# A change to a kernel

A Trainium2 kernel in Tile. Each change is traced through the code before it is run; then its result is given, and at the end why.

## The inputs

From the reference program:

~~~python
kernel_name = 'mk_conv_preact_d2_conv_nchw64_e1c7c7'
def setup_inputs(seed: int = 0):
    np.random.seed(seed)
    _w = jnp.asarray
    def _rec_inputs():
        import jax
        import jax.numpy as jnp
        _gk = jax.random.key(seed)
        x = -0.0006537 + 1.001 * jax.random.normal(jax.random.fold_in(_gk, 1), (4, 64, 96, 96), jnp.float32)
        return x
    x = _rec_inputs()
    def _L0_conv_setup():
        import jax, jax.numpy as jnp
        import numpy as np
        key = jax.random.key(seed)
        ks = jax.random.split(key, 10)
        B, C, H, W = (4, 64, 96, 96)
        C8 = C // 8
        R = C // 16
        s = 0.05
        return {'x': jax.random.normal(ks[0], (B, C, H, W), dtype=jnp.float32), 'wq': jax.random.normal(ks[1], (C8, C), dtype=jnp.float32) * s, 'bq': jnp.zeros((C8,), dtype=jnp.float32), 'wk': jax.random.normal(ks[2], (C8, C), dtype=jnp.float32) * s, 'bk': jnp.zeros((C8,), dtype=jnp.float32), 'wv': jax.random.normal(ks[3], (C, C), dtype=jnp.float32) * s, 'bv': jnp.zeros((C,), dtype=jnp.float32), 'ca_w1': jax.random.normal(ks[4], (R, C), dtype=jnp.float32) * s, 'ca_w2': jax.random.normal(ks[5], (C, R), dtype=jnp.float32) * s}
    _L0_conv_all = _L0_conv_setup()
    _L0_conv_in = {k: v for k, v in _L0_conv_all.items() if k in ('wq', 'bq', 'wk', 'bk', 'wv', 'bv', 'ca_w1', 'ca_w2', )}
    del _L0_conv_all
    def _L1_conv_setup():
        import jax, jax.numpy as jnp
        import numpy as np
        key = jax.random.key(seed)
        ks = jax.random.split(key, 5)
        B, C_in, C_out, H, W, k = (16, 64, 64, 256, 256, 16)
        scale = 1.0 / (C_in * C_out)
        return {'u': jax.random.normal(ks[0], (B, C_in, H, W), dtype=jnp.float32), 'W_pos_re': scale * jax.random.normal(ks[1], (C_in, C_out, k, k), dtype=jnp.float32), 'W_pos_im': scale * jax.random.normal(ks[2], (C_in, C_out, k, k), dtype=jnp.float32), 'W_neg_re': scale * jax.random.normal(ks[3], (C_in, C_out, k, k), dtype=jnp.float32), 'W_neg_im': scale * jax.random.normal(ks[4], (C_in, C_out, k, k), dtype=jnp.float32)}
    _L1_conv_all = _L1_conv_setup()
    _L1_conv_in = {k: v for k, v in _L1_conv_all.items() if k in ('W_pos_re', 'W_pos_im', 'W_neg_re', 'W_neg_im', )}
    del _L1_conv_all
    return {
        "x": x,
        "L0_conv_wq": _L0_conv_in["wq"],
        "L0_conv_bq": _L0_conv_in["bq"],
        "L0_conv_wk": _L0_conv_in["wk"],
        "L0_conv_bk": _L0_conv_in["bk"],
        "L0_conv_wv": _L0_conv_in["wv"],
        "L0_conv_bv": _L0_conv_in["bv"],
        "L0_conv_ca_w1": _L0_conv_in["ca_w1"],
        "L0_conv_ca_w2": _L0_conv_in["ca_w2"],
        "L1_conv_W_pos_re": _L1_conv_in["W_pos_re"],
        "L1_conv_W_pos_im": _L1_conv_in["W_pos_im"],
        "L1_conv_W_neg_re": _L1_conv_in["W_neg_re"],
        "L1_conv_W_neg_im": _L1_conv_in["W_neg_im"],
    }
~~~

## The kernel

This version passes the check below.

~~~python
from contextlib import ExitStack
import concourse.bass as bass
import concourse.tile as tile
from concourse import mybir
from concourse.masks import make_identity
from concourse._compat import with_exitstack
F32 = mybir.dt.float32
F32R = mybir.dt.float32r
AF = mybir.ActivationFunctionType
ALU = mybir.AluOpType
AX = mybir.AxisListType
PSUM = bass.MemoryType.PSUM
P = 128
B, C, H, W = 4, 64, 96, 96
N = H * W
NPAIR = B // 2
C8 = C // 8
R = C // 16
KW = 16
KH = 32
NB = 512
NBLK = N // NB
NCH = N // P
BURST = 6
PART = 3
WKH = 2
GN_EPS = 1e-5
@with_exitstack
def tile_kernel(ctx: ExitStack, tc: tile.TileContext, x, wqT, bq, wkT, bk, wvT, bv,
                w1T, w2T, spec, fw, fh, gh, gw, pairavg, low, out):
    nc = tc.nc
    xf = x.rearrange("b c h w -> (b c) (h w)")
    outf = out.rearrange("b c h w -> (b c) (h w)")
    const = ctx.enter_context(tc.tile_pool(name="const", bufs=1))
    xpool = ctx.enter_context(tc.tile_pool(name="xpool", bufs=1))
    small = ctx.enter_context(tc.tile_pool(name="small", bufs=2))
    xs = []
    for p in range(NPAIR):
        xt = xpool.tile([P, N], F32, tag=f"x{p}", name=f"x{p}")
        for s in range(4):
            cols = bass.ts(s, N // 4)
            nc.sync.dma_start(xt[:, cols], xf[bass.ts(p, P), cols])
        xs.append(xt)
    ident = const.tile([P, P], F32, tag="ident", name="ident")
    make_identity(nc, ident)
    pav = const.tile([P, P], F32, tag="pav", name="pav")
    nc.scalar.dma_start(pav, pairavg)
    nhalf = const.tile([P, 1], F32, tag="nhalf", name="nhalf")
    nc.vector.memset(nhalf, -0.5)
    def rep_weights(wT, bias, name):
        wt = const.tile([P, P], F32, tag=name, name=name)
        bt = const.tile([P, 1], F32, tag=name + "b", name=name + "b")
        nc.vector.memset(wt, 0.0)
        nc.vector.memset(bt, 0.0)
        for r in range(4):
            b = r % 2
            for g in range(4):
                o = 32 * r + 8 * g
                nc.scalar.dma_start(wt[b * C:(b + 1) * C, o:o + C8], wT)
                nc.scalar.dma_start(bt[o:o + C8, :], bias)
        return wt, bt
    wq_sb, bq_sb = rep_weights(wqT, bq, "wq")
    wk_sb, bk_sb = rep_weights(wkT, bk, "wk")
    low_sb = const.tile([P, 2], F32, tag="low", name="low_sb")
    nc.scalar.dma_start(low_sb, low)
    wv_sb = const.tile([P, P], F32, tag="wv", name="wv")
    w1_sb = const.tile([P, 2 * R], F32, tag="w1", name="w1")
    w2_sb = const.tile([2 * R, P], F32, tag="w2", name="w2")
    bv_sb = const.tile([P, 2, C], F32, tag="bv", name="bv")
    nc.vector.memset(wv_sb, 0.0)
    nc.vector.memset(w1_sb, 0.0)
    nc.vector.memset(w2_sb, 0.0)
    for b in range(2):
        nc.scalar.dma_start(wv_sb[b * C:(b + 1) * C, b * C:(b + 1) * C], wvT)
        nc.scalar.dma_start(w1_sb[b * C:(b + 1) * C, b * R:(b + 1) * R], w1T)
        nc.scalar.dma_start(w2_sb[b * R:(b + 1) * R, b * C:(b + 1) * C], w2T)
        nc.scalar.dma_start(bv_sb[:, b, :], bv.to_broadcast([P, C]))
    fw_sb = const.tile([W, 3 * KW], F32, tag="fw", name="fw_sb")
    fh_sb = const.tile([H, 2, 3 * KH], F32, tag="fh", name="fh_sb")
    gh_sb = const.tile([2 * KH, H], F32, tag="gh", name="gh_sb")
    gw_sb = const.tile([2 * KW, W], F32, tag="gw", name="gw_sb")
    nc.scalar.dma_start(fw_sb, fw)
    nc.scalar.dma_start(fh_sb, fh)
    nc.scalar.dma_start(gh_sb, gh)
    nc.scalar.dma_start(gw_sb, gw)
    turn = [0]
    def evacuate(dst, src):
        turn[0] ^= 1
        if turn[0]:
            nc.vector.tensor_copy(dst, src)
        else:
            nc.scalar.copy(dst, src)
    def bn(stats, xt, s):
        nc.vector.bn_stats(stats[:, s, :], xt[:, bass.ts(s, NB)])
    def group_stats(stats, pool, tag, name):
        mv = small.tile([P, 2], F32, tag="mv", name=f"mv_{name}")
        nc.vector.bn_aggr(mv, stats.rearrange("p s k -> p (s k)"))
        pm = pool.tile([P, NB], F32, tag=tag, name=f"pm_{name}")
        nc.tensor.matmul(pm[:, 0:1], pav, mv[:, 0:1], start=True, stop=True)
        mr = small.tile([P, 2], F32, tag="mr", name=f"mr_{name}")
        nc.vector.tensor_copy(mr[:, 0:1], pm[:, 0:1])
        d = small.tile([P, 1], F32, tag="d", name=f"d_{name}")
        nc.vector.tensor_tensor(d, mv[:, 0:1], mr[:, 0:1], ALU.subtract)
        t = small.tile([P, 1], F32, tag="t", name=f"t_{name}")
        nc.vector.scalar_tensor_tensor(t, d, d, mv[:, 1:2], ALU.mult, ALU.add)
        pv = pool.tile([P, NB], F32, tag=tag, name=f"pv_{name}")
        nc.tensor.matmul(pv[:, 0:1], pav, t, start=True, stop=True)
        ve = small.tile([P, 1], F32, tag="ve", name=f"ve_{name}")
        nc.vector.tensor_scalar(ve, pv[:, 0:1], GN_EPS, None, ALU.add)
        nc.gpsimd.tensor_tensor(mr[:, 1:2], ve, nhalf, ALU.pow)
        return mr
    def normalize(dst, src, mr):
        nc.vector.tensor_scalar(dst, src, mr[:, 0:1], mr[:, 1:2], ALU.subtract, ALU.mult)
    stats1 = []
    with tc.tile_pool(name="xn", bufs=1) as xnp, \
            tc.tile_pool(name="kv", bufs=1) as kvp, \
            tc.tile_pool(name="q", bufs=2) as qp, \
            tc.tile_pool(name="att", bufs=2) as attp, \
            tc.tile_pool(name="ps_s", bufs=1, space=PSUM) as ps_s, \
            tc.tile_pool(name="ps_a", bufs=2, space=PSUM) as ps_a:
        eb = [ps_s.tile([P, PART, NB], F32, tag=f"e{i}", name=f"e{i}") for i in range(2)]
        def halves(src, bias, name):
            u = qp.tile([P, NB], F32, tag="full", name=f"full_{name}")
            h = qp.tile([P, NB], F32R, tag="high", name=f"high_{name}")
            nc.vector.tensor_scalar(u, src, bias, None, ALU.add)
            nc.vector.tensor_copy(h, u)
            return u, h
        def low_or_high(dst, u, h, is_low):
            nc.vector.scalar_tensor_tensor(dst, h.bitcast(F32), is_low, u, ALU.mult, ALU.add)
        for p in range(NPAIR):
            xt = xs[p]
            stats = small.tile([P, NBLK, 6], F32, tag="stats", name=f"stats0_{p}")
            for s in range(NBLK):
                bn(stats, xt, s)
            mr = group_stats(stats, ps_a, "a", f"l0_{p}")
            xn = xnp.tile([P, N], F32, tag="xn", name=f"xn_{p}")
            kT = kvp.tile([P, NCH // 2, P], F32R, tag="kT", name=f"kT_{p}")
            vT = kvp.tile([P, NCH, P], F32, tag="vT", name=f"vT_{p}")
            for s in range(NBLK):
                cols = bass.ts(s, NB)
                normalize(xn[:, cols], xt[:, cols], mr)
                pp = eb[s % 2]
                nc.tensor.matmul(pp[:, 0, :], wk_sb, xn[:, cols], start=True, stop=True)
                for i in range(4):
                    j = 4 * s + i
                    nc.tensor.matmul(pp[:, 1, bass.ts(i, P)], xn[:, bass.ts(j, P)], wv_sb,
                                     start=True, stop=True)
                ku, kh = halves(pp[:, 0, :], bk_sb, f"k_{p}_{s}")
                for e in range(2):
                    rows = slice(64 * e, 64 * e + 64)
                    of_e = [t[rows, :].rearrange("p (a e m) -> p a e m", e=2, m=P)[:, :, e, :]
                            for t in (ku, kh)]
                    low_or_high(kT[rows, 2 * s:2 * s + 2, :], *of_e, low_sb[rows, 1:2])
                nc.vector.tensor_tensor(
                    vT[:, 4 * s:4 * s + 4, :],
                    pp[:, 1, :].rearrange("p (i m) -> p i m", m=P),
                    bv_sb.rearrange("p b c -> p (b c)").unsqueeze(1).to_broadcast([P, 4, P]),
                    ALU.add)
            sums = small.tile([P, NBLK], F32, tag="sums", name=f"sums_{p}")
            maxs = small.tile([P, NBLK], F32, tag="maxs", name=f"maxs_{p}")
            def project_q(n):
                pq = ps_a.tile([P, NB], F32, tag="a", name=f"pq_{p}_{n}")
                nc.tensor.matmul(pq, wq_sb, xn[:, bass.ts(n, NB)], start=True, stop=True)
                qu, qh = halves(pq, bq_sb, f"q_{p}_{n}")
                q = qp.tile([P, NB], F32R, tag="q", name=f"q_{p}_{n}")
                low_or_high(q, qu, qh, low_sb[:, 0:1])
                return q
            def energies(n, g, q):
                for i in range(BURST):
                    t = BURST * g + i
                    r = 32 * (t % 4)
                    nc.tensor.matmul(eb[i // PART][:, i % PART, :], kT[r:r + 32, t // 4, :],
                                     q[r:r + 32, :], start=True, stop=True)
                at = attp.tile([P, BURST, NB], F32, tag="att", name=f"at_{p}_{n}_{g}")
                for h in range(BURST // PART):
                    nc.scalar.activation(at[:, bass.ts(h, PART), :], eb[h], AF.Sigmoid)
                return at
            def values(acc, g, at):
                for i in range(BURST):
                    j, b = (BURST * g + i) // 2, i % 2
                    half = slice(b * C, (b + 1) * C)
                    nc.tensor.matmul(acc[half, :], vT[:, j, half], at[:, i, :],
                                     start=(j == 0), stop=(j == NCH - 1))
            bursts = 2 * NCH // BURST
            q = project_q(0)
            at = energies(0, 0, q)
            for n in range(NBLK):
                acc = ps_a.tile([P, NB], F32, tag="a", name=f"acc_{p}_{n}")
                for g in range(bursts):
                    nxt = None
                    if g + 1 < bursts:
                        nxt = energies(n, g + 1, q)
                    elif n + 1 < NBLK:
                        q = qn
                        nxt = energies(n + 1, 0, q)
                    values(acc, g, at)
                    at = nxt
                    if g == bursts - 4 and n + 1 < NBLK:
                        qn = project_q(n + 1)
                blk = xn[:, bass.ts(n, NB)]
                nc.vector.scalar_tensor_tensor(blk, acc, 1.0, blk, ALU.mult, ALU.add,
                                               accum_out=sums[:, n:n + 1])
                nc.vector.tensor_reduce(maxs[:, n:n + 1], blk, AX.X, ALU.max)
            f = small.tile([P, 2], F32, tag="f", name=f"f_{p}")
            tot = small.tile([P, 1], F32, tag="tot", name=f"tot_{p}")
            nc.vector.tensor_reduce(tot, sums, AX.X, ALU.add)
            nc.vector.tensor_scalar(f[:, 0:1], tot, 1.0 / N, None, ALU.mult)
            nc.vector.tensor_reduce(f[:, 1:2], maxs, AX.X, ALU.max)
            ph = ps_a.tile([P, NB], F32, tag="a", name=f"ph_{p}")
            nc.tensor.matmul(ph[:2 * R, 0:2], w1_sb, f, start=True, stop=True)
            hid = small.tile([2 * R, 2], F32, tag="hid", name=f"hid_{p}")
            nc.vector.tensor_scalar(hid, ph[:2 * R, 0:2], 0.0, None, ALU.max)
            pg = ps_a.tile([P, NB], F32, tag="a", name=f"pg_{p}")
            nc.tensor.matmul(pg[:, 0:2], w2_sb, hid, start=True, stop=True)
            gsum = small.tile([P, 1], F32, tag="gsum", name=f"gsum_{p}")
            nc.vector.tensor_reduce(gsum, pg[:, 0:2], AX.X, ALU.add)
            gate = small.tile([P, 1], F32, tag="gate", name=f"gate_{p}")
            nc.scalar.activation(gate, gsum, AF.Sigmoid)
            stats = const.tile([P, NBLK, 6], F32, tag=f"stats1_{p}", name=f"stats1_{p}")
            for s in range(NBLK):
                cols = bass.ts(s, NB)
                nc.vector.scalar_tensor_tensor(xt[:, cols], xn[:, cols], gate, xt[:, cols],
                                               ALU.mult, ALU.add)
                bn(stats, xt, s)
            stats1.append(stats)
    with tc.tile_pool(name="big", bufs=1) as big, \
            tc.tile_pool(name="wspec", bufs=3) as wp, \
            tc.tile_pool(name="strip", bufs=3) as sp, \
            tc.tile_pool(name="ps1", bufs=8, space=PSUM) as ps:
        def bank(name):
            return ps.tile([P, NB], F32, tag="b", name=name)
        u = big.tile([P, KH, KW, 3, B], F32, tag="u", name="u")
        for p in range(NPAIR):
            mr = group_stats(stats1[p], ps, "b", f"l1_{p}")
            xT = big.tile([W, H, P], F32, tag="t48", name=f"xT_{p}")
            for g in range(H // 4):
                strip = sp.tile([P, 4, W], F32, tag="strip", name=f"strip_{p}_{g}")
                normalize(strip.rearrange("p h w -> p (h w)"),
                          xs[p][:, bass.ts(g, 4 * W)], mr)
                pt = bank(f"pt_{p}_{g}")
                for i in range(4):
                    nc.tensor.transpose(pt[:W, bass.ts(i, P)], strip[:, i, :], ident)
                evacuate(xT[:, 4 * g:4 * g + 4, :],
                         pt[:W, :].rearrange("w (h m) -> w h m", m=P))
            a = big.tile([H, 2, KW, 3, C], F32, tag="t24", name=f"a_{p}")
            for g in range(P // 8):
                pa = bank(f"pa_{p}_{g}")
                for i in range(8):
                    nc.tensor.matmul(pa[:H, bass.ts(i, 3 * KW)], xT[:, :, 8 * g + i], fw_sb,
                                     start=True, stop=True)
                b, c0 = 8 * g // C, 8 * g % C
                evacuate(a[:, b, :, :, c0:c0 + 8].rearrange("h k s c -> h c s k"),
                         pa[:H, :8 * 3 * KW].rearrange("h (c s k) -> h c s k", s=3, k=KW))
            for b in range(2):
                for g in range(KW // 4):
                    pu = bank(f"pu_{p}_{b}_{g}")
                    for i in range(4):
                        kw = 4 * g + i
                        o = pu[:, bass.ts(i, 3 * KH)]
                        nc.tensor.matmul(
                            o, a[:, b, kw, 1:3, :].rearrange("h s c -> h (s c)"),
                            fh_sb[:, 0, :], start=True, stop=False)
                        nc.tensor.matmul(
                            o, a[:, b, kw, 0:2, :].rearrange("h s c -> h (s c)"),
                            fh_sb[:, 1, :], start=False, stop=True)
                    evacuate(
                        u[:, :, 4 * g:4 * g + 4, :, 2 * p + b].rearrange("q h k s -> q k s h"),
                        pu[:, :4 * 3 * KH].rearrange("q (k s h) -> q k s h", s=3, h=KH))
        v = big.tile([C, B, KW, 3, KH], F32, tag="t24", name="v")
        for g in range(KH // WKH):
            wt = wp.tile([P, WKH, KW, C], F32, tag="wt", name=f"wt_{g}")
            nc.sync.dma_start(wt.rearrange("q h k o -> q (h k o)"), spec[g])
            for i in range(WKH):
                kh = WKH * g + i
                pv = bank(f"pv_{kh}")
                for kw in range(KW):
                    nc.tensor.matmul(pv[:C, bass.ts(kw, 3 * B)], wt[:, i, kw, :],
                                     u[:, kh, kw, :, :].rearrange("q s b -> q (s b)"),
                                     start=True, stop=True)
                evacuate(v[:, :, :, :, kh].rearrange("o b k s -> o k s b"),
                         pv[:C, :KW * 3 * B].rearrange("o (k s b) -> o k s b", s=3, b=B))
        for p in range(NPAIR):
            vt = big.tile([2 * KH, 2, 2, KW, C], F32, tag="u", name=f"vt_{p}")
            for b in range(2):
                for e in range(2):
                    for g in range(KW // 8):
                        pt = bank(f"pvt_{p}_{b}_{e}_{g}")
                        for i in range(8):
                            nc.tensor.transpose(
                                pt[:2 * KH, bass.ts(i, C)],
                                v[:, 2 * p + b, 8 * g + i, 1 - e:3 - e, :]
                                .rearrange("o s h -> o (s h)"),
                                ident[:C, :C])
                        evacuate(vt[:, b, e, 8 * g:8 * g + 8, :],
                                 pt[:2 * KH, :].rearrange("q (k o) -> q k o", o=C))
            z = big.tile([2 * KW, H, P], F32, tag="t48", name=f"z_{p}")
            for g in range(P // 4):
                pz = bank(f"pz_{p}_{g}")
                for i in range(4):
                    b, o = (4 * g + i) // C, (4 * g + i) % C
                    nc.tensor.matmul(pz[:2 * KW, bass.ts(i, H)],
                                     vt[:, b, :, :, o].rearrange("q e k -> q (e k)"), gh_sb,
                                     start=True, stop=True)
                evacuate(z[:, :, 4 * g:4 * g + 4].rearrange("q h m -> q m h"),
                         pz[:2 * KW, :4 * H].rearrange("q (m h) -> q m h", h=H))
            for g in range(H // 4):
                py = bank(f"py_{p}_{g}")
                for i in range(4):
                    nc.tensor.matmul(py[:, bass.ts(i, W)], z[:, 4 * g + i, :], gw_sb,
                                     start=True, stop=True)
                cols = bass.ts(g, 4 * W)
                nc.vector.tensor_tensor(xs[p][:, cols], py[:, :4 * W], xs[p][:, cols], ALU.add)
                if g % 4 == 3:
                    cols = bass.ts(g // 4, 16 * W)
                    nc.sync.dma_start(outf[bass.ts(p, P), cols], xs[p][:, cols])
def _constants():
    import numpy as np
    kh = np.r_[0:KH // 2, H - KH // 2:H]
    kw = np.arange(KW)
    tw = 2 * np.pi * ((np.arange(W)[:, None] * kw) % W) / W
    th = 2 * np.pi * ((np.arange(H)[:, None] * kh) % H) / H
    cw, sw, ch, sh = np.cos(tw), np.sin(tw), np.cos(th), np.sin(th)
    ortho = 1.0 / np.sqrt(H * W)
    fw = np.concatenate([-sw, cw, sw], 1) * ortho
    fh = np.stack([np.concatenate([-sh, ch, sh], 1), np.concatenate([ch, sh, -ch], 1)], 1)
    gh = np.concatenate([ch.T, sh.T], 0)
    twice = np.where(kw == 0, 1.0, 2.0)[:, None] * ortho
    gw = np.concatenate([twice * cw.T, -twice * sw.T], 0)
    pairavg = np.kron(np.eye(P // 2), np.full((2, 2), 0.5))
    row = np.arange(P)
    low = -np.stack([row // 8 % 2, row // 16 % 2], 1)
    named = {"fw": fw, "fh": fh, "gh": gh, "gw": gw, "pairavg": pairavg, "low": low}
    return {k: np.ascontiguousarray(a, dtype=np.float32) for k, a in named.items()}
def kernel(**inputs):
    import numpy as np
    import concourse.bacc as bacc
    from concourse.bass_utils import run_bass_kernel_spmd
    given = {k: np.asarray(a) for k, a in inputs.items()}
    l0 = {k[len("L0_conv_"):]: a for k, a in given.items() if k.startswith("L0_conv_")}
    rows = [np.stack([given[f"L1_conv_W_{s}_re"], given[f"L1_conv_W_{s}_im"]])
            .transpose(3, 0, 1, 4, 2) for s in ("pos", "neg")]
    spec = np.concatenate(rows).reshape(KH // WKH, WKH, P, KW, C).transpose(0, 2, 1, 3, 4)
    sent = {
        "x": given["x"],
        "wqT": l0["wq"].T, "bq": l0["bq"].reshape(C8, 1),
        "wkT": l0["wk"].T, "bk": l0["bk"].reshape(C8, 1),
        "wvT": l0["wv"].T, "bv": l0["bv"].reshape(1, C),
        "w1T": l0["ca_w1"].T, "w2T": l0["ca_w2"].T,
        "spec": spec.reshape(KH // WKH, P, WKH * KW * C),
        **_constants(),
    }
    nc = bacc.Bacc("TRN2", target_bir_lowering=False, num_devices=1)
    arrays, args = {}, []
    for name, a in sent.items():
        arrays[f"in_{name}_dram"] = np.ascontiguousarray(a)
        args.append(nc.dram_tensor(f"in_{name}_dram", a.shape, mybir.dt.from_np(a.dtype),
                                   kind="ExternalInput").ap())
    args.append(nc.dram_tensor("out_0_dram", (B, C, H, W), F32, kind="ExternalOutput").ap())
    with tile.TileContext(nc) as tc:
        tile_kernel(tc, *args)
    r = run_bass_kernel_spmd(nc, [arrays], core_ids=[0])
    return r.results[0]["out_0_dram"]
~~~

## The check

Each version is built for the chip and then run in the instruction-level simulator with its race detector on. The run must end, and the outputs must be finite and agree with the reference within bounds. A version can fail by a data race, a semaphore race, a deadlock, NaN or inf, wrong values, a read of memory that it has not written, or a refusal by the build. The simulator fills memory that was never written with NaN and refuses most reads of bytes that still belong to an earlier tile. Tile gives a tile its slot at its first write; tiles of one tag take their slots in the order in which the code first writes them, while other ready work may be reordered; a deadlock over slots is found when the kernel is built.

## Change 1, to the kernel above

~~~diff
--- before.py
+++ after.py
@@ -23,7 +23,7 @@
 NCH = N // P
 BURST = 6
 PART = 3
-WKH = 2
+UPAD = 32 - 3 * B
 GN_EPS = 1e-5
 @with_exitstack
 def tile_kernel(ctx: ExitStack, tc: tile.TileContext, x, wqT, bq, wkT, bk, wvT, bv,
@@ -77,12 +77,14 @@
         nc.scalar.dma_start(bv_sb[:, b, :], bv.to_broadcast([P, C]))
     fw_sb = const.tile([W, 3 * KW], F32, tag="fw", name="fw_sb")
     fh_sb = const.tile([H, 2, 3 * KH], F32, tag="fh", name="fh_sb")
-    gh_sb = const.tile([2 * KH, H], F32, tag="gh", name="gh_sb")
-    gw_sb = const.tile([2 * KW, W], F32, tag="gw", name="gw_sb")
+    gh_sb = const.tile([P, H], F32, tag="gh", name="gh_sb")
+    gw_sb = const.tile([P, W], F32, tag="gw", name="gw_sb")
     nc.scalar.dma_start(fw_sb, fw)
     nc.scalar.dma_start(fh_sb, fh)
-    nc.scalar.dma_start(gh_sb, gh)
-    nc.scalar.dma_start(gw_sb, gw)
+    for r in range(2):
+        nc.scalar.dma_start(gh_sb[bass.ts(r, 2 * KH), :], gh)
+    for r in range(4):
+        nc.scalar.dma_start(gw_sb[bass.ts(r, 2 * KW), :], gw)
     turn = [0]
     def evacuate(dst, src):
         turn[0] ^= 1
@@ -224,12 +226,15 @@
                 bn(stats, xt, s)
             stats1.append(stats)
     with tc.tile_pool(name="big", bufs=1) as big, \
-            tc.tile_pool(name="wspec", bufs=3) as wp, \
+            tc.tile_pool(name="wspec", bufs=5) as wp, \
             tc.tile_pool(name="strip", bufs=3) as sp, \
+            tc.tile_pool(name="vm", bufs=2) as vmp, \
             tc.tile_pool(name="ps1", bufs=8, space=PSUM) as ps:
         def bank(name):
             return ps.tile([P, NB], F32, tag="b", name=name)
-        u = big.tile([P, KH, KW, 3, B], F32, tag="u", name="u")
+        ut = big.tile([P, KH * KW * 3 * B + UPAD], F32, tag="u", name="u")
+        nc.vector.memset(ut[:, KH * KW * 3 * B:], 0.0)
+        u = ut[:, :KH * KW * 3 * B].rearrange("q (h k s b) -> q h k s b", k=KW, s=3, b=B)
         for p in range(NPAIR):
             mr = group_stats(stats1[p], ps, "b", f"l1_{p}")
             xT = big.tile([W, H, P], F32, tag="t48", name=f"xT_{p}")
@@ -266,53 +271,69 @@
                     evacuate(
                         u[:, :, 4 * g:4 * g + 4, :, 2 * p + b].rearrange("q h k s -> q k s h"),
                         pu[:, :4 * 3 * KH].rearrange("q (k s h) -> q k s h", s=3, h=KH))
-        v = big.tile([C, B, KW, 3, KH], F32, tag="t24", name="v")
-        for g in range(KH // WKH):
-            wt = wp.tile([P, WKH, KW, C], F32, tag="wt", name=f"wt_{g}")
-            nc.sync.dma_start(wt.rearrange("q h k o -> q (h k o)"), spec[g])
-            for i in range(WKH):
-                kh = WKH * g + i
-                pv = bank(f"pv_{kh}")
-                for kw in range(KW):
-                    nc.tensor.matmul(pv[:C, bass.ts(kw, 3 * B)], wt[:, i, kw, :],
-                                     u[:, kh, kw, :, :].rearrange("q s b -> q (s b)"),
-                                     start=True, stop=True)
-                evacuate(v[:, :, :, :, kh].rearrange("o b k s -> o k s b"),
-                         pv[:C, :KW * 3 * B].rearrange("o (k s b) -> o k s b", s=3, b=B))
-        for p in range(NPAIR):
-            vt = big.tile([2 * KH, 2, 2, KW, C], F32, tag="u", name=f"vt_{p}")
-            for b in range(2):
-                for e in range(2):
-                    for g in range(KW // 8):
-                        pt = bank(f"pvt_{p}_{b}_{e}_{g}")
-                        for i in range(8):
-                            nc.tensor.transpose(
-                                pt[:2 * KH, bass.ts(i, C)],
-                                v[:, 2 * p + b, 8 * g + i, 1 - e:3 - e, :]
-                                .rearrange("o s h -> o (s h)"),
-                                ident[:C, :C])
-                        evacuate(vt[:, b, e, 8 * g:8 * g + 8, :],
-                                 pt[:2 * KH, :].rearrange("q (k o) -> q k o", o=C))
-            z = big.tile([2 * KW, H, P], F32, tag="t48", name=f"z_{p}")
-            for g in range(P // 4):
-                pz = bank(f"pz_{p}_{g}")
-                for i in range(4):
-                    b, o = (4 * g + i) // C, (4 * g + i) % C
-                    nc.tensor.matmul(pz[:2 * KW, bass.ts(i, H)],
-                                     vt[:, b, :, :, o].rearrange("q e k -> q (e k)"), gh_sb,
-                                     start=True, stop=True)
-                evacuate(z[:, :, 4 * g:4 * g + 4].rearrange("q h m -> q m h"),
-                         pz[:2 * KW, :4 * H].rearrange("q (m h) -> q m h", h=H))
-            for g in range(H // 4):
-                py = bank(f"py_{p}_{g}")
-                for i in range(4):
-                    nc.tensor.matmul(py[:, bass.ts(i, W)], z[:, 4 * g + i, :], gw_sb,
-                                     start=True, stop=True)
-                cols = bass.ts(g, 4 * W)
-                nc.vector.tensor_tensor(xs[p][:, cols], py[:, :4 * W], xs[p][:, cols], ALU.add)
-                if g % 4 == 3:
-                    cols = bass.ts(g // 4, 16 * W)
-                    nc.sync.dma_start(outf[bass.ts(p, P), cols], xs[p][:, cols])
+        vt = big.tile([P, 2, 2, KW, C], F32, tag="t24", name="vt")
+        queues = [nc.sync, nc.scalar, nc.gpsimd]
+        for q in range(KH // 4):
+            wts = []
+            for g in range(4):
+                wt = wp.tile([P, KW, C], F32, tag="wt", name=f"wt_{q}_{g}")
+                nc.sync.dma_start(wt.rearrange("q k o -> q (k o)"), spec[4 * q + g])
+                wts.append(wt)
+            vm = vmp.tile([P, KW, C], F32, tag="vm", name=f"vm_{q}")
+            for half in range(2):
+                pv = bank(f"pv_{q}_{half}")
+                for k in range(KW // 2):
+                    kw = half * (KW // 2) + k
+                    for g in range(4):
+                        at = ((4 * q + g) * KW + kw) * 3 * B
+                        nc.tensor.matmul(pv[bass.ts(g, 32), bass.ts(k, C)], ut[:, at:at + 32],
+                                         wts[g][:, kw, :], start=True, stop=True)
+                evacuate(vm[:, bass.ts(half, KW // 2), :],
+                         pv.rearrange("q (k o) -> q k o", o=C))
+            rows = vm.rearrange("(g r) k o -> g r (k o)", g=4)
+            for e in range(2):
+                for part in range(2):
+                    slot = ((1, 2), (0, 1))[e][part]
+                    for p in range(NPAIR):
+                        for b in range(2):
+                            to = 64 * p + 32 * part + 4 * q
+                            queues[(2 * e + part) % 2].dma_start(
+                                vt[to:to + 4, b, e, :, :].rearrange("q k o -> q (k o)"),
+                                rows[:, B * slot + 2 * p + b, :])
+        HH = H // 2
+        z = big.tile([P, HH, P], F32, tag="t48", name="z")
+        for m0 in range(0, P, 10):
+            n = min(10, P - m0)
+            pz = [bank(f"pz_{m0}_{p}") for p in range(NPAIR)]
+            for i in range(n):
+                b, o = divmod(m0 + i, C)
+                for half in range(2):
+                    for p in range(NPAIR):
+                        rows = bass.ts(p, 2 * KH)
+                        nc.tensor.matmul(
+                            pz[p][bass.ts(2 * p + half, 2 * KW), bass.ts(i, HH)],
+                            vt[rows, b, :, :, o].rearrange("q e k -> q (e k)"),
+                            gh_sb[rows, bass.ts(half, HH)], start=True, stop=True)
+            for p in range(NPAIR):
+                rows = bass.ts(p, 4 * KW)
+                evacuate(z[rows, :, m0:m0 + n].rearrange("q h m -> q m h"),
+                         pz[p][rows, :n * HH].rearrange("q (m h) -> q m h", h=HH))
+        HG = 4
+        for g in range(H // 2 // HG):
+            py = [bank(f"py_{g}_{r}") for r in range(4)]
+            for i in range(HG):
+                for r in range(4):
+                    rows = bass.ts(r, 2 * KW)
+                    nc.tensor.matmul(py[r][:, bass.ts(i, W)], z[rows, HG * g + i, :],
+                                     gw_sb[rows, :], start=True, stop=True)
+            for r in range(4):
+                p, first = r // 2, r % 2 * (H // 2)
+                cols = bass.ds((first + HG * g) * W, HG * W)
+                nc.vector.tensor_tensor(xs[p][:, cols], py[r][:, :HG * W], xs[p][:, cols],
+                                        ALU.add)
+                if g % 3 == 2:
+                    cols = bass.ds((first + HG * (g - 2)) * W, 3 * HG * W)
+                    queues[r % 2].dma_start(outf[bass.ts(p, P), cols], xs[p][:, cols])
 def _constants():
     import numpy as np
     kh = np.r_[0:KH // 2, H - KH // 2:H]
@@ -339,14 +360,14 @@
     l0 = {k[len("L0_conv_"):]: a for k, a in given.items() if k.startswith("L0_conv_")}
     rows = [np.stack([given[f"L1_conv_W_{s}_re"], given[f"L1_conv_W_{s}_im"]])
             .transpose(3, 0, 1, 4, 2) for s in ("pos", "neg")]
-    spec = np.concatenate(rows).reshape(KH // WKH, WKH, P, KW, C).transpose(0, 2, 1, 3, 4)
+    spec = np.concatenate(rows)
     sent = {
         "x": given["x"],
         "wqT": l0["wq"].T, "bq": l0["bq"].reshape(C8, 1),
         "wkT": l0["wk"].T, "bk": l0["bk"].reshape(C8, 1),
         "wvT": l0["wv"].T, "bv": l0["bv"].reshape(1, C),
         "w1T": l0["ca_w1"].T, "w2T": l0["ca_w2"].T,
-        "spec": spec.reshape(KH // WKH, P, WKH * KW * C),
+        "spec": spec.reshape(KH, P, KW * C),
         **_constants(),
     }
     nc = bacc.Bacc("TRN2", target_bir_lowering=False, num_devices=1)
~~~

### Trace

1. The diff, in order.
   - `WKH` goes and `UPAD = 32 - 3 * B` = 20 arrives.
   - `gh_sb` and `gw_sb` grow to 128 partitions and are filled by 2 and 4 DMAs on the scalar queue.
   - Pool `wspec` gets `bufs=5`; a new pool `vm` gets `bufs=2`.
   - `u` becomes a view of flat `ut` (tag `u`), with a memset of its last 20 columns.
   - The spectral product now writes `[32, 64]` blocks into four quadrants of `pv`, evacuates into `vm`, and scatters by DMA into one `vt` (tag `t24`). The transposes go.
   - `z` becomes `[P, 48, P]` (tag `t48`), using row and column tiles.
   - `py` becomes four banks per group; output DMAs use sync and scalar.
   - Host: `spec` is `[32, 128, 1024]`.

2. `gh_sb`, `gw_sb`: `bass.ts(r, 64)` for r=0,1 and `bass.ts(r, 32)` for r=0..3 cover partitions 0..127. The sources have 64 and 32 rows. Every row is written.

3. `ut`: 32\*16\*3\*4 = 6144 columns plus 20. The slice `ut[:, at:at + 32]` has `at = ((4q+g)*16+kw)*12`. First trip: 0..31. Middle, kh=16, kw=0: 3072..3103. Last: 6132..6163, which ends at column 6164, the tile's width. Are the 20 extra columns ever unwritten? Inside they are neighbouring `u` values, evacuated for all p, b, g; past 6143 the memset supplies zeros. Closed by `nc.vector.memset(ut[:, KH * KW * 3 * B:], 0.0)`.

4. Product: stationary `[128, 32]`, moving `wts[g][:, kw, :]` `[128, 64]`, giving `[32, 64]` at partitions 32g, columns 64k. For k=7 columns 448..511 fill the 2 KiB bank. Orientation: row s\*4+b, column o, the transpose of the old `pv`. Each matmul has `start=True, stop=True`; the Trainium skill's PSUM page says the clear touches bits, not data, over bank and written quadrants, so finished blocks survive. Column tiles may share a bank on disjoint partitions. All 128 rows are written before `evacuate(vm...)` reads them.

5. `wt`: four tiles live per q, five slots. wt_1_0 takes the fifth; wt_1_1 needs wt_0_0 released, which follows the q=0 matmuls, themselves needing only loads already issued. Can this form a cycle? The sync queue carries wt loads, then vt stores that wait on `vm`, which waits on PE work fed by earlier loads. No cycle. `vm_2` waits for the 16 DMAs that read `vm_0`, also earlier.

6. Scatter: `rows[:, B*slot + 2p + b, :]` picks partitions 32g + index, g=0..3, as dim 0 with a step of 32 rows, then 1024 contiguous elements. The DMA rule takes partitions from dim 0, which this satisfies. The target is `64p + 32part + 4q`, four rows, i.e. kh = 4q+g. q=0: 0..3; q=4, p=0, part=1: 48..51; q=7, p=1, part=1: 124..127. The slots (1,2) and (0,1) match the old `1 - e:3 - e`. With b, e looped, all of `vt` is written. Tag `t24` held `a_1`, whose last readers are the pu matmuls; Tile makes the first vt DMA wait for its release.

7. `z`: K=64 at partition 0 or 64, M=32, N=48. `q (e k)` merges, since 16\*64 = 1024 is the e step. Ten columns make 480 ≤ 512; the last trip m0=120 has n=8. Do two row tiles meet in one bank? `pz[p]` is separate per p and p fixes the row tile, so no. Rows 64p+32half hold (e,k), and the evacuation reads exactly partitions 64p..64p+63, columns to 48n. Tag `t48` waits for `xT_1`.

8. `py`: `z[rows, 4g+i, :]` has K=32 at 32r, M=128, and `gw_sb[rows, :]` lies on the same partitions. Each row tile r has its own bank, four per group out of eight. `first` is 0 or 48; g=0 covers h 0..3 and 48..51; g=11 covers 44..47 and 92..95. Stores after g=2,5,8,11 cover 12 rows each, after the adds. All 9216 columns leave.

9. Host `spec`: concatenated shape (32, 2, 64, 16, 64) reshaped to (32, 128, 1024): row (re/im, cin), column (kw, cout), matching `wt`. Values agree with the old layout.

10. SBUF. While the second block is open, `const`, `xpool` and `small` stay open as well. Bytes per partition, each tile rounded to 32:
   - xpool: 2\*36864 = 73728.
   - const: seven 512-byte tiles (ident, pav, wq, wk, wv, w2, bv) 3584; nhalf, two biases, low, w1: 160; fw 192, fh 768, gh 384, gw 384: 1728; two stats1 at 448: 896. Sum 6368.
   - small, two slots: ten small tags 640, stats 896, sums and maxs 384. Sum 1920.
   - big: `u` 24656 → 24672; `t48` 49152 (still set by `xT`); `t24` 24576 (set by `a`). Sum 98400.
   - wspec 5\*4096 = 20480; strip 3\*1536 = 4608; vm 2\*4096 = 8192.
   Total 73728+6368+1920+98400+20480+4608+8192 = 213696.

11. The limit: the Trainium skill's SBUF page gives 224 KiB active less 16 KiB scratch, 208 KiB = 212992. The sum exceeds it by 704 bytes. Is the old version consistent? Its second block had wspec 24576, no vm, u 24576: 213696 − 96 − 20480 − 8192 + 24576 = 209504, which fits. The first block: 82016 + 36864 + 18432 + 36864 + 12288 + 24576 = 211040, which fits too. So the count does not contradict the passing code.

12. Does rounding decide it? Without any rounding: const 6228, small 1264, u 24656, total 212884, 108 bytes under. With the 32-byte padding of SBUF tiles, the small tags of `const` and `small` alone push it over. The halved `z` and smaller `vt` give nothing back, since `xT` and `a` set their tags' sizes.

13. Weighing: indices, quadrants, row tiles, waits and coverage all close. The one fault found is space: certain on every schedule if the limit is exactly 208 KiB with padded tiles, and met at build. The margin is narrow either way, so a pass stays possible; then the riskiest access would be `ut[:, at:at + 32]`, closed by the memset. Forecast: the build refuses the kernel for lack of SBUF.

Verdict before the run: the build refuses it (chance of passing: 42 in 100).

### Result

The version was refused by the build.

~~~text
ValueError: Not enough space for pool "vm" with 8 kb per partition, max_allocated=0 in MemoryType.SB. There was 7.15625 kb per partition left
  Pool allocated at kernel.py:231
  line 381, in kernel: tile_kernel(tc, *args)
~~~

## Trying a fix

Steps 10 and 11 found this fault. Pool "vm" needs 8 kb, which is 8192 bytes, and 7.15625 kb is 7328, so 864 bytes are missing against the 704 counted. Dropping one 1536-byte `strip` slot covers that and keeps the five `wspec` and two `vm` slots.

~~~diff
--- before.py
+++ after.py
@@ -228,5 +228,5 @@
     with tc.tile_pool(name="big", bufs=1) as big, \
             tc.tile_pool(name="wspec", bufs=5) as wp, \
-            tc.tile_pool(name="strip", bufs=3) as sp, \
+            tc.tile_pool(name="strip", bufs=2) as sp, \
             tc.tile_pool(name="vm", bufs=2) as vmp, \
             tc.tile_pool(name="ps1", bufs=8, space=PSUM) as ps:
~~~

Pool `strip` shrinks from 4608 to 3072 bytes, so 8864 bytes remain for the 8192 of `vm`, with 672 spare. With two slots, each strip waits only for the transposes of the strip two before it, which need no later strip, so no cycle arises. The remaining risk is a fault hidden behind the refusal: the scatter's partition-strided DMA source, or the row and column tiles of `pz`. Steps 6 and 7 hold for both, so a pass is likely. Chance of passing: 85 in 100.

The patched version passed the check.

The pass confirms that 1536 bytes from `strip` are enough for "vm", and that the check finds no second fault behind the refusal; the patched version was not run on a chip. It cures the fault for the check, since every pool now fits. It gives up one `strip` buffer of overlap and keeps all of the change. Taking `wspec` from five slots to four would free 4096 bytes, a place to mend that no run tested.

## Why change 1 failed

A pool must fit into what the pools still open leave in each partition; the rule comes from the build's message. Before the change these lines were protected by having no `vm`: with `wspec` at 24576 bytes, the second block's 209504 stayed within the SBUF page's 212992. The saving of 4096 in `wspec` did not pay for the 8192 of `vm` and the 96 more for `ut`.

On a chip. The build refuses this version, so no program exists and nothing reaches a chip.

The trace in hindsight. Steps 10 and 11 decided it: the byte sum over the pools open together gave the real cause. Step 11's "exceeds it by 704 bytes" is 160 short of the 864 that the message gives; the printed lines do not explain those 160 bytes. Step 12's unrounded total of 212884, "108 bytes under", is counted right, but with the 160 added even that would be over by 52. The result settles step 13's doubt whether the build refuses the version, but not the exact limit. The patched version differs only in `strip` and passed, so the run bears out the forecasts of steps 3 to 9 for the simulator.

To carry over. When a change adds a pool or slots or enlarges a tile, add up every pool open at that point in padded bytes. Size each tag by its largest tile, because shrinking one tile of a shared tag frees nothing while a larger one remains.
